# First version of a fused DLRM tower in raw Bass: embedding gather, pairwise interactions and a three-layer MLP with hand-placed semaphores

A Trainium2 kernel in raw Bass, reviewed for correctness before it was run.

## The reference

~~~python
import numpy as np
import jax
import jax.numpy as jnp
def _softmax(x, axis=-1):
    return jax.nn.softmax(x, axis=axis)
def _gelu(x):
    return jax.nn.gelu(x, approximate=True)
def _silu(x):
    return jax.nn.silu(x)
def _sigmoid(x):
    return jax.nn.sigmoid(x)
def _layernorm(x, axis=-1, eps=1e-05):
    m = jnp.mean(x, axis=axis, keepdims=True)
    v = jnp.var(x, axis=axis, keepdims=True)
    return (x - m) / jnp.sqrt(v + eps)
def _scatter_add(tgt, idx, src, axis=0):
    return tgt.at[idx].add(src)
def _segment_sum(src, seg, n):
    return jax.ops.segment_sum(src, seg, n)
kernel_name = 'mk_dlrm_tower_d1_rec_r8_fac55b'
def setup_inputs(seed: int=0):
    np.random.seed(seed)
    _w = jnp.asarray
    def _rec_inputs():
        import jax
        import jax.numpy as jnp
        _tk = jax.random.key(seed)
        ids = jnp.stack([jax.random.randint(jax.random.fold_in(_tk, 200 + f), (512,), 0, v, jnp.int32) for f, v in enumerate([12500, 1250, 125000, 1250, 12500, 12500, 1000, 1250, 1250, 1250, 12500, 1250, 1000, 1000, 1250, 12500, 1250, 1000, 12500, 1250, 1000, 1250, 1000, 1250, 1000, 12500])], axis=1)
        tbl_0 = 0.05 * jax.random.normal(jax.random.fold_in(_tk, 500 + 0), (12500, 128), jnp.float32)
        tbl_1 = 0.05 * jax.random.normal(jax.random.fold_in(_tk, 500 + 1), (1250, 128), jnp.float32)
        tbl_2 = 0.05 * jax.random.normal(jax.random.fold_in(_tk, 500 + 2), (125000, 128), jnp.float32)
        tbl_3 = 0.05 * jax.random.normal(jax.random.fold_in(_tk, 500 + 3), (1250, 128), jnp.float32)
        tbl_4 = 0.05 * jax.random.normal(jax.random.fold_in(_tk, 500 + 4), (12500, 128), jnp.float32)
        tbl_5 = 0.05 * jax.random.normal(jax.random.fold_in(_tk, 500 + 5), (12500, 128), jnp.float32)
        tbl_6 = 0.05 * jax.random.normal(jax.random.fold_in(_tk, 500 + 6), (1000, 128), jnp.float32)
        tbl_7 = 0.05 * jax.random.normal(jax.random.fold_in(_tk, 500 + 7), (1250, 128), jnp.float32)
        tbl_8 = 0.05 * jax.random.normal(jax.random.fold_in(_tk, 500 + 8), (1250, 128), jnp.float32)
        tbl_9 = 0.05 * jax.random.normal(jax.random.fold_in(_tk, 500 + 9), (1250, 128), jnp.float32)
        tbl_10 = 0.05 * jax.random.normal(jax.random.fold_in(_tk, 500 + 10), (12500, 128), jnp.float32)
        tbl_11 = 0.05 * jax.random.normal(jax.random.fold_in(_tk, 500 + 11), (1250, 128), jnp.float32)
        tbl_12 = 0.05 * jax.random.normal(jax.random.fold_in(_tk, 500 + 12), (1000, 128), jnp.float32)
        tbl_13 = 0.05 * jax.random.normal(jax.random.fold_in(_tk, 500 + 13), (1000, 128), jnp.float32)
        tbl_14 = 0.05 * jax.random.normal(jax.random.fold_in(_tk, 500 + 14), (1250, 128), jnp.float32)
        tbl_15 = 0.05 * jax.random.normal(jax.random.fold_in(_tk, 500 + 15), (12500, 128), jnp.float32)
        tbl_16 = 0.05 * jax.random.normal(jax.random.fold_in(_tk, 500 + 16), (1250, 128), jnp.float32)
        tbl_17 = 0.05 * jax.random.normal(jax.random.fold_in(_tk, 500 + 17), (1000, 128), jnp.float32)
        tbl_18 = 0.05 * jax.random.normal(jax.random.fold_in(_tk, 500 + 18), (12500, 128), jnp.float32)
        tbl_19 = 0.05 * jax.random.normal(jax.random.fold_in(_tk, 500 + 19), (1250, 128), jnp.float32)
        tbl_20 = 0.05 * jax.random.normal(jax.random.fold_in(_tk, 500 + 20), (1000, 128), jnp.float32)
        tbl_21 = 0.05 * jax.random.normal(jax.random.fold_in(_tk, 500 + 21), (1250, 128), jnp.float32)
        tbl_22 = 0.05 * jax.random.normal(jax.random.fold_in(_tk, 500 + 22), (1000, 128), jnp.float32)
        tbl_23 = 0.05 * jax.random.normal(jax.random.fold_in(_tk, 500 + 23), (1250, 128), jnp.float32)
        tbl_24 = 0.05 * jax.random.normal(jax.random.fold_in(_tk, 500 + 24), (1000, 128), jnp.float32)
        tbl_25 = 0.05 * jax.random.normal(jax.random.fold_in(_tk, 500 + 25), (12500, 128), jnp.float32)
        _rk = jax.random.fold_in(_tk, 7)
        r_dense_features = -0.000520686 + 1.00062 * jax.random.normal(jax.random.fold_in(_rk, 101), (512, 128), jnp.float32)
        W_top1 = 0.0405887 * jax.random.normal(jax.random.fold_in(_tk, 801), (607, 512), jnp.float32)
        W_top2 = 0.0441942 * jax.random.normal(jax.random.fold_in(_tk, 802), (512, 256), jnp.float32)
        W_top3 = 0.0625 * jax.random.normal(jax.random.fold_in(_tk, 803), (256, 1), jnp.float32)
        b_top1 = jnp.zeros((512,), jnp.float32)
        b_top2 = jnp.zeros((256,), jnp.float32)
        return (r_dense_features, ids, tbl_0, tbl_1, tbl_2, tbl_3, tbl_4, tbl_5, tbl_6, tbl_7, tbl_8, tbl_9, tbl_10, tbl_11, tbl_12, tbl_13, tbl_14, tbl_15, tbl_16, tbl_17, tbl_18, tbl_19, tbl_20, tbl_21, tbl_22, tbl_23, tbl_24, tbl_25, W_top1, b_top1, W_top2, b_top2, W_top3)
    r_dense_features, ids, tbl_0, tbl_1, tbl_2, tbl_3, tbl_4, tbl_5, tbl_6, tbl_7, tbl_8, tbl_9, tbl_10, tbl_11, tbl_12, tbl_13, tbl_14, tbl_15, tbl_16, tbl_17, tbl_18, tbl_19, tbl_20, tbl_21, tbl_22, tbl_23, tbl_24, tbl_25, W_top1, b_top1, W_top2, b_top2, W_top3 = _rec_inputs()
    def _L0_rec_setup():
        import jax, jax.numpy as jnp
        import numpy as np
        F = 26
        N = F + 1
        _TRIU_I, _TRIU_J = np.triu_indices(N, k=1)
        key = jax.random.key(seed)
        k1, k2 = jax.random.split(key)
        B, D = (2048, 128)
        dense_features = jax.random.normal(k1, (B, D), dtype=jnp.float32)
        sparse_features = jax.random.normal(k2, (B, F, D), dtype=jnp.float32)
        return {'dense_features': dense_features, 'sparse_features': sparse_features}
    _L0_rec_all = _L0_rec_setup()
    _L0_rec_in = {k: v for k, v in _L0_rec_all.items() if k in ()}
    del _L0_rec_all
    return {'r_dense_features': r_dense_features, 'ids': ids, 'tbl_0': tbl_0, 'tbl_1': tbl_1, 'tbl_2': tbl_2, 'tbl_3': tbl_3, 'tbl_4': tbl_4, 'tbl_5': tbl_5, 'tbl_6': tbl_6, 'tbl_7': tbl_7, 'tbl_8': tbl_8, 'tbl_9': tbl_9, 'tbl_10': tbl_10, 'tbl_11': tbl_11, 'tbl_12': tbl_12, 'tbl_13': tbl_13, 'tbl_14': tbl_14, 'tbl_15': tbl_15, 'tbl_16': tbl_16, 'tbl_17': tbl_17, 'tbl_18': tbl_18, 'tbl_19': tbl_19, 'tbl_20': tbl_20, 'tbl_21': tbl_21, 'tbl_22': tbl_22, 'tbl_23': tbl_23, 'tbl_24': tbl_24, 'tbl_25': tbl_25, 'W_top1': W_top1, 'b_top1': b_top1, 'W_top2': W_top2, 'b_top2': b_top2, 'W_top3': W_top3}
def reference(r_dense_features, ids, tbl_0, tbl_1, tbl_2, tbl_3, tbl_4, tbl_5, tbl_6, tbl_7, tbl_8, tbl_9, tbl_10, tbl_11, tbl_12, tbl_13, tbl_14, tbl_15, tbl_16, tbl_17, tbl_18, tbl_19, tbl_20, tbl_21, tbl_22, tbl_23, tbl_24, tbl_25, W_top1, b_top1, W_top2, b_top2, W_top3):
    import jax
    import jax.numpy as jnp
    def _L0_rec_ref(dense_features, sparse_features):
        import jax, jax.numpy as jnp
        import numpy as np
        F = 26
        N = F + 1
        _TRIU_I, _TRIU_J = np.triu_indices(N, k=1)
        combined = jnp.concatenate([dense_features[:, None, :], sparse_features], axis=1)
        interactions = jnp.einsum('bnd,bmd->bnm', combined, combined)
        interactions_flat = interactions[:, _TRIU_I, _TRIU_J]
        return jnp.concatenate([dense_features, interactions_flat], axis=1)
    e = jnp.stack([tbl_0[ids[:, 0]], tbl_1[ids[:, 1]], tbl_2[ids[:, 2]], tbl_3[ids[:, 3]], tbl_4[ids[:, 4]], tbl_5[ids[:, 5]], tbl_6[ids[:, 6]], tbl_7[ids[:, 7]], tbl_8[ids[:, 8]], tbl_9[ids[:, 9]], tbl_10[ids[:, 10]], tbl_11[ids[:, 11]], tbl_12[ids[:, 12]], tbl_13[ids[:, 13]], tbl_14[ids[:, 14]], tbl_15[ids[:, 15]], tbl_16[ids[:, 16]], tbl_17[ids[:, 17]], tbl_18[ids[:, 18]], tbl_19[ids[:, 19]], tbl_20[ids[:, 20]], tbl_21[ids[:, 21]], tbl_22[ids[:, 22]], tbl_23[ids[:, 23]], tbl_24[ids[:, 24]], tbl_25[ids[:, 25]]], axis=1)
    z = _L0_rec_ref(r_dense_features, e)
    z = z.reshape(z.shape[0], -1)
    h = jnp.concatenate([z, r_dense_features], axis=1)
    h = jnp.maximum(h @ W_top1 + b_top1, 0.0)
    h = jnp.maximum(h @ W_top2 + b_top2, 0.0)
    y = h @ W_top3
    return y
_drawn_inputs = setup_inputs
def setup_inputs(seed=0):
    import zlib
    import numpy as np
    out = dict(_drawn_inputs(seed))
    spreads = {'b_top1': (0.0, 0.1), 'b_top2': (0.0, 0.1)}
    factors = {}
    for name, (base, spread) in spreads.items():
        noise = np.random.default_rng([zlib.crc32(name.encode()), seed]).standard_normal(out[name].shape)
        drawn = base * np.exp(spread * noise) if base else spread * noise
        out[name] = jnp.asarray(drawn.astype(out[name].dtype))
    for name, factor in factors.items():
        out[name] = (out[name] * factor).astype(out[name].dtype)
    return out
~~~

## The kernel

A first version; none has passed the check yet.

The kernel gathers 26 embedding rows per sample, transposes each feature on TensorE, and forms the pairwise dot products four samples at a time as one 128-by-104 Gram matmul. ScalarE and VectorE copy the diagonal blocks into a layout indexed by feature and batch. That layout multiplies a zero-padded rearrangement of `W_top1`, so no triangular gather is needed, and the two dense blocks of `W_top1` are summed beforehand. The transposes of tile t are interleaved with the interactions and MLP of tile t-1, and ScalarE and VectorE share the PSUM evacuation.

~~~python
from contextlib import ExitStack
import concourse.bass as bass
from concourse import mybir
P = 128
ALU = mybir.AluOpType
ACT = mybir.ActivationFunctionType
F32 = mybir.dt.float32
I32 = mybir.dt.int32
Q = 4
QP = P // Q
LINE = 4
SAMPLES = 4
SLOT = P
HALVES = 2
def dlrm_tower(nc, dense, ids, tables, W1, b1, W2, b2, W3, out):
    B, D = dense.shape
    F = len(tables)
    N = F + 1
    H1 = W1.shape[1]
    H2 = W2.shape[1]
    TILES = B // P
    LINES = -(-N // LINE)
    COLS = N - 1
    T4 = -(-COLS // Q)
    M1, M2 = H1 // P, H2 // P
    GROUPS = P // SAMPLES // HALVES
    HB = P // HALVES
    assert D == P and N <= QP and W1.shape[0] == 2 * D + N * (N - 1) // 2
    def first_pair_row(j):
        return D + j * N - j * (j + 1) // 2
    def steps(q):
        return len(range(q, COLS, Q))
    def line_features(g):
        return range(LINE * g, min(LINE * g + LINE, N))
    with ExitStack() as ctx:
        def sb(name, shape, dt=F32):
            return ctx.enter_context(nc.sbuf_tensor(name, shape, dt))
        def psum(name, shape):
            return ctx.enter_context(nc.psum_tensor(name, shape, F32))
        def sem(name):
            return ctx.enter_context(nc.semaphore(name))
        ids_sb = sb("ids_sb", [P, TILES, F], I32)
        rows = sb("rows", [P, TILES, N, D])
        turned = sb("turned", [P, TILES, P, QP])
        pairs = sb("pairs", [P, T4, B])
        ident = sb("ident", [P, P])
        w_pairs = sb("w_pairs", [P, T4, H1])
        w_dense = sb("w_dense", [P, 2, H1])
        w_dense_sum = sb("w_dense_sum", [P, H1])
        w2 = sb("w2", [P, M1, H2])
        w3 = sb("w3", [P, M2])
        bias1 = sb("bias1", [P, M1])
        bias2 = sb("bias2", [P, M2])
        h1 = sb("h1", [P, TILES, M1, P])
        h2 = sb("h2", [P, TILES, M2, P])
        y = sb("y", [1, B])
        ps_turn = [psum(f"ps_turn{i}", [P, LINE, P]) for i in range(2)]
        ps_pairs = psum("ps_pairs", [P, GROUPS, SLOT])
        ps_mlp = [psum(f"ps_mlp{i}", [P, LINE, P]) for i in range(2)]
        ids0_loaded = sem("ids0_loaded")
        ids_loaded = sem("ids_loaded")
        dense_loaded = sem("dense_loaded")
        ident_zeroed = sem("ident_zeroed")
        ident_ready = sem("ident_ready")
        gathered = [[sem(f"gathered_{t}_{g}") for g in range(LINES)] for t in range(TILES)]
        w_pairs_zeroed = sem("w_pairs_zeroed")
        w_pairs_loaded = sem("w_pairs_loaded")
        w_dense_loaded = sem("w_dense_loaded")
        w_dense_summed = sem("w_dense_summed")
        w2_loaded = sem("w2_loaded")
        small_loaded = sem("small_loaded")
        pads_zeroed = sem("pads_zeroed")
        turned_ps = sem("turned_ps")
        turned_act = sem("turned_act")
        turned_dve = sem("turned_dve")
        pairs_ps = sem("pairs_ps")
        pairs_act = sem("pairs_act")
        pairs_dve = sem("pairs_dve")
        h1_ps = sem("h1_ps")
        h1_act = sem("h1_act")
        h1_dve = sem("h1_dve")
        h2_ps = sem("h2_ps")
        h2_act = sem("h2_act")
        h2_dve = sem("h2_dve")
        y_ps = sem("y_ps")
        y_ready = sem("y_ready")
        y_stored = sem("y_stored")
        def act_lines(k):
            return (k + 1) // 2
        def dve_lines(k):
            return k // 2
        def copy_turned(copy, k):
            t, g = divmod(k, LINES)
            n = line_features(g)
            return copy(turned[:, t, :, n[0]:n[-1] + 1],
                        ps_turn[k % 2][:, 0:len(n), :].rearrange("d n b -> d b n"))
        def copy_pairs(copy, t, h, s, q):
            c = s * COLS + q
            b0 = t * P + h * HB + s
            src = ps_pairs[QP * s:QP * s + QP, :, c:c + Q * (steps(q) - 1) + 1:Q]
            dst = pairs[QP * q:QP * q + QP, 0:steps(q), b0:b0 + SAMPLES * (GROUPS - 1) + 1:SAMPLES]
            return copy(dst.rearrange("i t g -> i g t"), src)
        block = ctx.enter_context(nc.Block())
        @block.sync
        def _(sp):
            sp.dma_start(ids_sb[:, 0, :], ids[0:P, :]).then_inc(ids0_loaded, 16)
            sp.dma_start(ids_sb[:, 1:TILES, :],
                         ids[P:B, :].rearrange("(t p) f -> p t f", p=P)).then_inc(ids_loaded, 16)
            sp.dma_start(rows[:, :, 0, :], dense.rearrange("(t p) d -> p t d", p=P)).then_inc(dense_loaded, 16)
            sp.dma_start(w_dense[:, 0, :], W1[0:D, :]).then_inc(w_dense_loaded, 16)
            sp.dma_start(w_dense[:, 1, :], W1[W1.shape[0] - D:W1.shape[0], :]).then_inc(w_dense_loaded, 16)
            sp.wait_ge(w_pairs_zeroed, 1)
            for j in range(COLS):
                q, t4 = j % Q, j // Q
                r = first_pair_row(j)
                sp.dma_start(w_pairs[QP * q + j + 1:QP * q + N, t4, :],
                             W1[r:r + N - 1 - j, :]).then_inc(w_pairs_loaded, 16)
            sp.dma_start(w2[:, :, :], W2.rearrange("(k p) n -> p k n", p=P)).then_inc(w2_loaded, 16)
            with nc.allow_non_contiguous_dma(reason="biases and the last weights, one value per partition"):
                sp.dma_start(bias1[:, :], b1.rearrange("(m p) -> p m", p=P)).then_inc(small_loaded, 16)
                sp.dma_start(bias2[:, :], b2.rearrange("(m p) -> p m", p=P)).then_inc(small_loaded, 16)
                sp.dma_start(w3[:, :], W3.rearrange("(m p) o -> p (m o)", p=P)).then_inc(small_loaded, 16)
            sp.wait_ge(y_ready, TILES)
            sp.dma_start(out.rearrange("b o -> o b"), y[:, :]).then_inc(y_stored, 16)
            sp.wait_ge(y_stored, 16)
        @block.gpsimd
        def _(pool):
            nc.gpsimd.memset(ident[:, :], 0.0).then_inc(ident_zeroed, 1)
            pool.wait_ge(ident_zeroed, 1)
            nc.gpsimd.affine_select(out=ident[:, :], in_=ident[:, :], compare_op=ALU.not_equal, fill=1.0,
                                    base=0, pattern=[[-1, P]], channel_multiplier=1).then_inc(ident_ready, 1)
            for t in range(TILES):
                if t == 0:
                    pool.wait_ge(ids0_loaded, 16)
                if t == 1:
                    pool.wait_ge(ids_loaded, 16)
                for f in range(F):
                    pool.indirect_dma_start(
                        rows[:, t, 1 + f, :], None, tables[f],
                        bass.IndirectOffsetOnAxis(ids_sb[:, t, f:f + 1], 0),
                    ).then_inc(gathered[t][(1 + f) // LINE], 16)
        @block.tensor
        def _(pe):
            def turn(k):
                t, g = divmod(k, LINES)
                if k == 0:
                    pe.wait_ge(ident_ready, 1)
                    pe.wait_ge(dense_loaded, 16)
                n = line_features(g)
                pe.wait_ge(gathered[t][g], 16 * (len(n) - (g == 0)))
                if k >= 2:
                    if k % 2 == 0:
                        pe.wait_ge(turned_act, act_lines(k - 1))
                    else:
                        pe.wait_ge(turned_dve, dve_lines(k - 1))
                for i, f in enumerate(n):
                    mm = pe.transpose(ps_turn[k % 2][:, i, :], rows[:, t, f, :], ident[:, :])
                mm.then_inc(turned_ps, 1)
            def interact(t, h):
                if h == 0:
                    if t == 0:
                        pe.wait_ge(pads_zeroed, 1)
                    pe.wait_ge(turned_act, act_lines(LINES * (t + 1)))
                    pe.wait_ge(turned_dve, dve_lines(LINES * (t + 1)))
                u = HALVES * t + h
                if u:
                    pe.wait_ge(pairs_act, u)
                    pe.wait_ge(pairs_dve, u)
                for g in range(GROUPS):
                    b0 = h * HB + SAMPLES * g
                    four = turned[:, t, b0:b0 + SAMPLES, :]
                    mm = pe.matmul(ps_pairs[:, g, 0:SAMPLES * COLS], four.rearrange("d s n -> d (s n)"),
                                   four[:, :, 0:COLS], start=True, stop=True)
                mm.then_inc(pairs_ps, 1)
            def layer1(t, ms):
                if 0 in ms:
                    if t == 0:
                        pe.wait_ge(w_dense_summed, 1)
                        pe.wait_ge(w_pairs_loaded, 16 * COLS)
                    else:
                        pe.wait_ge(y_ready, t)
                    pe.wait_ge(pairs_act, HALVES * (t + 1))
                    pe.wait_ge(pairs_dve, HALVES * (t + 1))
                for m in ms:
                    o = ps_mlp[m // 2][:, m % 2, :]
                    pe.matmul(o, w_dense_sum[:, m * P:m * P + P], turned[:, t, :, 0], start=True, stop=False)
                    for t4 in range(T4):
                        K = QP * sum(t4 < steps(q) for q in range(Q))
                        mm = pe.matmul(o, w_pairs[0:K, t4, m * P:m * P + P], pairs[0:K, t4, t * P:t * P + P],
                                       start=False, stop=(t4 == T4 - 1))
                    if m % 2 == 1:
                        mm.then_inc(h1_ps, 1)
            def layer2(t):
                if t == 0:
                    pe.wait_ge(w2_loaded, 16)
                pe.wait_ge(h1_act, t + 1)
                pe.wait_ge(h1_dve, t + 1)
                for m in range(M2):
                    for k in range(M1):
                        mm = pe.matmul(ps_mlp[m][:, 2, :], w2[:, k, m * P:m * P + P], h1[:, t, k, :],
                                       start=(k == 0), stop=(k == M1 - 1))
                    mm.then_inc(h2_ps, 1)
            def layer3(t):
                if t == 0:
                    pe.wait_ge(small_loaded, 48)
                pe.wait_ge(h2_act, t + 1)
                pe.wait_ge(h2_dve, t + 1)
                for k in range(M2):
                    mm = pe.matmul(ps_mlp[0][0:1, 3, :], w3[:, k:k + 1], h2[:, t, k, :],
                                   start=(k == 0), stop=(k == M2 - 1))
                mm.then_inc(y_ps, 1)
            def rest(t, g):
                if g < HALVES:
                    interact(t, g)
                elif g == 2:
                    layer1(t, range(0, M1 // 2))
                elif g == 3:
                    layer1(t, range(M1 // 2, M1))
                elif g == 4:
                    layer2(t)
                elif g == 5:
                    layer3(t)
            for t in range(TILES + 1):
                for g in range(LINES):
                    if t < TILES:
                        turn(LINES * t + g)
                    if t >= 1:
                        rest(t - 1, g)
        @block.scalar
        def _(act):
            def copy(dst, src):
                return nc.scalar.activation(dst, src, ACT.Copy)
            for t in range(TILES + 1):
                for g in range(LINES):
                    k = LINES * t + g
                    if t < TILES and k % 2 == 0:
                        act.wait_ge(turned_ps, k + 1)
                        copy_turned(copy, k).then_inc(turned_act, 1)
                    if t == 0:
                        continue
                    if g < HALVES:
                        act.wait_ge(pairs_ps, HALVES * (t - 1) + g + 1)
                        for s in range(0, SAMPLES // 2):
                            for q in range(Q):
                                last = copy_pairs(copy, t - 1, g, s, q)
                        last.then_inc(pairs_act, 1)
                    elif g == 3:
                        if t == 1:
                            act.wait_ge(small_loaded, 48)
                        act.wait_ge(h1_ps, 2 * (t - 1) + 1)
                        for m in range(0, M1 // 2):
                            last = nc.scalar.activation(h1[:, t - 1, m, :], ps_mlp[0][:, m, :], ACT.Relu,
                                                        bias=bias1[:, m:m + 1])
                        last.then_inc(h1_act, 1)
                    elif g == 4:
                        act.wait_ge(h2_ps, M2 * (t - 1) + 1)
                        nc.scalar.activation(h2[:, t - 1, 0, :], ps_mlp[0][:, 2, :], ACT.Relu,
                                             bias=bias2[:, 0:1]).then_inc(h2_act, 1)
        @block.vector
        def _(dve):
            def copy(dst, src):
                return nc.vector.tensor_copy(dst, src)
            nc.vector.memset(w_pairs[:, :, :], 0.0).then_inc(w_pairs_zeroed, 1)
            nc.vector.memset(turned[:, :, :, N:QP], 0.0).then_inc(pads_zeroed, 1)
            dve.wait_ge(w_dense_loaded, 32)
            nc.vector.tensor_tensor(w_dense_sum[:, :], w_dense[:, 0, :], w_dense[:, 1, :],
                                    ALU.add).then_inc(w_dense_summed, 1)
            for t in range(TILES + 1):
                for g in range(LINES):
                    k = LINES * t + g
                    if t < TILES and k % 2 == 1:
                        dve.wait_ge(turned_ps, k + 1)
                        copy_turned(copy, k).then_inc(turned_dve, 1)
                    if t == 0:
                        continue
                    if g < HALVES:
                        dve.wait_ge(pairs_ps, HALVES * (t - 1) + g + 1)
                        for s in range(SAMPLES // 2, SAMPLES):
                            for q in range(Q):
                                last = copy_pairs(copy, t - 1, g, s, q)
                        last.then_inc(pairs_dve, 1)
                    elif g == 3:
                        if t == 1:
                            dve.wait_ge(small_loaded, 48)
                        dve.wait_ge(h1_ps, 2 * (t - 1) + 2)
                        for m in range(M1 // 2, M1):
                            last = nc.vector.tensor_scalar(h1[:, t - 1, m, :], ps_mlp[1][:, m % 2, :],
                                                           bias1[:, m:m + 1], 0.0, ALU.add, ALU.max)
                        last.then_inc(h1_dve, 1)
                    elif g == 4:
                        dve.wait_ge(h2_ps, M2 * (t - 1) + 2)
                        nc.vector.tensor_scalar(h2[:, t - 1, 1, :], ps_mlp[1][:, 2, :], bias2[:, 1:2], 0.0,
                                                ALU.add, ALU.max).then_inc(h2_dve, 1)
                    elif g == 5:
                        dve.wait_ge(y_ps, t)
                        nc.vector.tensor_copy(y[:, (t - 1) * P:t * P], ps_mlp[0][0:1, 3, :]).then_inc(y_ready, 1)
_TABLES = 26
_INS = (["r_dense_features", "ids"] + [f"tbl_{i}" for i in range(_TABLES)]
        + ["W_top1", "b_top1", "W_top2", "b_top2", "W_top3"])
def kernel(**inputs):
    import numpy as _np
    import concourse.bacc as _bacc
    from concourse import mybir as _mybir
    from concourse.bass_utils import run_bass_kernel_spmd as _run
    nc = _bacc.Bacc("TRN2", target_bir_lowering=False, num_devices=1)
    arrays, args = {}, {}
    for name in _INS:
        a = _np.ascontiguousarray(inputs[name])
        arrays[f"in_{name}_dram"] = a
        args[name] = nc.dram_tensor(f"in_{name}_dram", a.shape, _mybir.dt.from_np(a.dtype), kind="ExternalInput").ap()
    out = nc.dram_tensor("out_dram", (inputs["ids"].shape[0], 1), _mybir.dt.float32, kind="ExternalOutput").ap()
    dlrm_tower(nc, args["r_dense_features"], args["ids"], [args[f"tbl_{i}"] for i in range(_TABLES)],
               args["W_top1"], args["b_top1"], args["W_top2"], args["b_top2"], args["W_top3"], out)
    r = _run(nc, [arrays], core_ids=[0])
    return r.results[0]["out_dram"]
~~~

## The check

The check is the build for the chip, then a run in the instruction-level simulator with its race detector on. The run must end, and the outputs must be finite and agree with the reference within bounds. The ways it can end:

A. it passes
B. a data race: two accesses to the same memory (SBUF, PSUM or DRAM) that nothing orders, a PSUM bank conflict among them
C. a semaphore race: a wait that different increments can meet, or an increment or clear that is not ordered with a wait and can change what the wait sees
D. deadlock or hang: instructions wait on each other for ever, whether the build finds the cycle, the simulator stops, or the run times out
E. NaN or inf turns up in an output or on the way
F. wrong values: finite, but they differ from the reference by more than the check allows
G. a read of memory that was never written or still holds another tile's data, or an access out of bounds
H. the build refuses the kernel: no space, an operand or instruction that the hardware rules do not allow, or a check of the builder such as low-precision accumulation
I. the chip stops the program with an error

## The review, before the run

Sizes: TILES=4, LINES=7, COLS=26, T4=7, GROUPS=16, M1=4, M2=2. SBUF needs about 175,000 bytes per partition against roughly 208 KiB usable. PSUM is 2 + 4 + 2 = 8 banks, exactly full. About 55 semaphores are used.

**ps_turn.** Even lines go to bank 0 and ScalarE, odd lines to bank 1 and VectorE. `turn(k)` waits for the copy of k-2. For k=8, `act_lines(7)`=4 covers lines 0, 2, 4, 6; for k=3, `dve_lines(2)`=1 covers line 1. The short line (g=6, three features) is copied only over `0:len(n)`. Safe.

**gathered.** Line 0 has three gathers plus the dense row, lines 1 to 5 have four, and line 6 has three. `16 * (len(n) - (g == 0))` gives 48, 64 and 48, each the full total on its own semaphore. No partial count is waited for here, nor on `w_dense_loaded` (32), `w_pairs_loaded` (416) or `small_loaded` (48).

**turned.** `interact` waits for `act_lines(7(t+1))`, `dve_lines(7(t+1))` and `pads_zeroed`. Columns 27 to 31 are therefore zero before they enter the stationary operand. Each tile has its own slice, so nothing is overwritten.

**ps_pairs.** PE refills it only after `pairs_act` and `pairs_dve` reach u=2t+h. ScalarE reads s=0,1 (partitions 0–63) while VectorE reads s=2,3 (64–127) of the same four banks. The Trainium skill's PSUM page says collisions are per bank and 32-partition quadrant, so these reads are legal. A detector working by whole bank would object.

**pairs.** The two engines write interleaved columns, `b0 = t * P + h * HB + s` with step 4, so their bytes are disjoint. The last slice ends at 451+61=512. For t4=6 only q=0,1 exist; K=64 keeps the unwritten rows 64–127 out of the matmul.

**ps_mlp.** Layer 1 uses slots 0 and 1 of both banks, layer 2 slot 2, layer 3 slot 3 of bank 0.
- `layer1(t)` waits `y_ready >= t`. VectorE raises it after its own h1 and h2 reads of the previous tile.
- ScalarE's reads are covered because `layer2` waited `h1_act` and `layer3` waited `h2_act`.
- While ScalarE reads bank 0, PE writes bank 1.
- Accumulation groups in a bank run one after another, each closed with `stop` before the next `start`. Clearing the written bits of a finished group loses nothing.

**Deadlock.** At outer t=1 the order is turn(7), interact(0,0), turn(8), interact(0,1), turn(9), layer1 and so on. ScalarE and VectorE follow the same t,g order, and each of their waits on a PE counter (`turned_ps`, `pairs_ps`, `h1_ps`, `h2_ps`, `y_ps`) names an earlier PE step. SP issues `w_dense` before waiting for `w_pairs_zeroed`, which is VectorE's first instruction. No cycle found.

**Same-engine hazards.** The identity's memset and `affine_select` are separated by `ident_zeroed`. Neither ScalarE nor VectorE reads an SBUF result that it wrote itself.

**Values.** Row j starts at `D + j * N - j * (j + 1) // 2`, which matches the strict upper triangle; 128+351=479 is where the second dense block starts. Gram column `s*26 + q + 4*t4` lands at partition 32q+n, where `w_pairs` holds the weight for (j, n), n>j. Rows with n<=j are finite and meet zeros. The MLP layouts `(k p)` and `(m p)` agree with h1, h2 and the biases. All arithmetic is fp32.

**Builder.** The weakest point is `pe.matmul(ps_pairs[:, g, 0:SAMPLES * COLS], ...)`: the output is two-dimensional (104) while the moving operand is 4 by 26. Counts agree, so it should pass unless shapes are compared dimension by dimension. The element-wise bias loads sit inside `allow_non_contiguous_dma`. Partition shifts in `copy_pairs` start at multiples of 32.

The place deserving least trust is the Gram block: that operand shape, and the two engines evacuating the same banks by quadrant.

A 0.76, B 0.08, C 0.01, D 0.02, E 0.01, F 0.03, G 0.02, H 0.06, I 0.01

Forecast: A

## The result

The version passed the check.

## Why

The run shows only that the whole version passes. There is no earlier try and no run with a line left out, so the orderings below are read from the code, and every consequence of a slip is not run.

**Line 6 of `turned`.** Before `interact(0, 0)`, PE has passed `turn(6)`, which waits `act_lines(5)` = 3, and `turn(7)`, which waits `dve_lines(6)` = 3. Those cover lines 0 to 5. Only `pe.wait_ge(turned_act, act_lines(LINES * (t + 1)))`, with `act_lines(7)` = 4, covers line 6, features 24 to 26. One line fewer gives `act_lines(6)` = 3, and the Gram matmul could read those columns before ScalarE had written them.

**Pads.** The stationary operand takes all 32 columns of each sample, and features fill only 27. `nc.vector.memset(turned[:, :, :, N:QP], 0.0)` with `pads_zeroed` fills the rest. Without it, Gram rows 27 to 31 of each quadrant come from unwritten memory. The Gram matmul would then read memory that was never written, and the zero rows of `w_pairs` are no excuse for that.

**The short last step of layer 1.** For t4=6 only q=0 and q=1 have a column, since `steps(q)` is 7, 7, 6, 6. `K = QP * sum(t4 < steps(q) for q in range(Q))` then gives 64. A fixed K of 128 would read rows 64 to 127 of `pairs`, which nobody writes for that step.

**The second half of `pairs`.** `interact(t, 1)` waits for u = 2t+1 copies, so on PE only the first half is ordered when layer 1 begins. `pe.wait_ge(pairs_act, HALVES * (t + 1))` and its VectorE twin close the second half. Lowered by one, they would leave batch columns 64 to 127 of the tile unordered.

**Shared banks in `ps_pairs`.** ScalarE takes s=0,1 and VectorE s=2,3, so `ps_pairs[QP * s:QP * s + QP, ...]` keeps them in partitions 0–63 and 64–127. Splitting by q instead would put both engines in one bank and quadrant. PE refills the banks only after both counters reach u.

**`ps_mlp`.** `layer2` waits for `h1_act` and `h1_dve`, and `layer3` for `h2_act` and `h2_dve`, so the banks have no reader when PE returns to them. At the tile boundary there is more than one guard. `pe.wait_ge(y_ready, t)` is one. Another is `pairs_dve`: VectorE copies y for tile t-1 before it copies any pairs of tile t, so that wait already implies the y copy in program order.

**Weights.** `w_pairs_zeroed` orders the memset before the 26 row loads, and 16 * 26 = 416 is the full total of `w_pairs_loaded`. A smaller wait could be met while some load was still in flight.

**Operand shapes.** The builder accepted the Gram matmul, with a flat output of 104 columns and a moving operand of 4 by 26.

The evidence does not settle whether the detector judges PSUM conflicts by whole bank, by quadrant or by a finer rule, or whether the simultaneous bank reads actually overlapped in simulated time. It also does not say how close the values came to the bounds.

## On a chip

The Trainium skill's PSUM page reports that two engines in different quadrants of one bank ran clean on trn2, which supports the split evacuation of `ps_pairs`, but this kernel has not been run on a chip. Nothing shown settles the accuracy of its fp32 matmuls there, or the timing of its 104 indirect gathers.

## The review in hindsight

The forecast was right. The deciding step was to work through the reuse of each PSUM bank with numbers and to tie the loads it names to full-total waits. "K=64 keeps the unwritten rows 64–127 out of the matmul" and the note that the pad columns are zero before they enter the stationary operand closed the two likeliest reads of memory that was never written.

The two places it trusted least, the flat Gram output against a 4-by-26 operand and the two engines in the same banks, were both accepted. Its reason for the second, separate 32-partition quadrants, is sound. Whether the detector uses that same rule is not shown.

Two things could have been tighter. For VectorE's reads of `ps_mlp` at the tile boundary it credits `y_ready` alone, although `pairs_dve` already implies the y copy through VectorE's program order. For `turned` it quotes the right wait without isolating what that wait alone protects, which for tile 0 is line 6. It also leaves out the ids waits on the gather queue and the final store behind `sp.wait_ge(y_ready, TILES)`; both are correct in the code.

## What to carry to other kernels

When two engines empty the same PSUM banks with no wait between them, check that the split runs along 32-partition quadrants and that the refill waits for both engines. When a padded layout feeds a matmul, find who writes every padded row and whether the last, shorter step limits K to written rows, because zero weights do not cancel NaN. For each wait, list what earlier waits on the same engine already cover; what remains is the part that an off-by-one could expose.
